# Rotary attention layer with token-shifted gated squared-ReLU feed-forward, 32 sequences

A Trainium2 kernel in raw Bass, and a series of changes to it. Each change is traced through the code, then its result is given.

The engines walk through steps b from −3 to 33 (the sync engine from −2), the middle 26 of them in a hardware loop of pairs. In one step different stages serve different sequences: loading and the first norm work on b+3, the query and key projections and the rotation on b+2, the values on b+1, attention on b, the second norm and feed-forward on b−1, and the stored output on b−2. All ordering between engines is explicit: each stage raises a semaphore a fixed number of times per sequence, and `count(per, n)` turns a place in a sequence into a threshold. At start-up the tensor engine transposes seven weights into PSUM banks of `d_ps`, `st_ps`, `s_ps` and `pv_ps`. The vector engine splits six of them into `w_hi` and `w_lo`, copies `u`, and raises `wT_done` once per weight, after which those banks serve the layer itself.

## The inputs

The reference program's inputs, by name, type and shape:

~~~text
L0_attn_x: float32 [32, 512, 256]
L0_attn_Wq: float32 [256, 256]
L0_attn_Wk: float32 [256, 256]
L0_attn_Wv: float32 [256, 256]
L0_attn_Wu: float32 [256, 256]
L0_attn_bu: float32 [256]
L0_ffn_W_r: float32 [256, 256]
L0_ffn_W_k: float32 [256, 256]
L0_ffn_W_v: float32 [256, 256]
L0_ffn_mu_r: float32 [256]
L0_ffn_mu_k: float32 [256]
~~~

## The kernel

This version passes the check below. Parts that the changes do not touch are left out, as marked.

~~~python
from contextlib import ExitStack
import concourse.bass as bass
from concourse import mybir
ALU = mybir.AluOpType
ACT = mybir.ActivationFunctionType
AX = mybir.AxisListType
F32 = mybir.dt.float32
F32R = mybir.dt.float32r
BF16 = mybir.dt.bfloat16
P = 128
B, T, C = 32, 512, 256
H, D = 16, 16
HALF = D // 2
CB = C // P
TC = T // P
GH = 4
NG = H // GH
UNITS = NG * TC
SCORES = UNITS * GH
LEAD = 7
COPIES = 6
SROWS = COPIES * D
MROWS = 3
VW = D + 1
SLOTS = 2
EPS = 1e-5
FIRST, LAST = -3, B + 1
LOOP_FROM, LOOP_PAIRS = 2, 13
CONSTS = 7
LOOP_TO = LOOP_FROM + 2 * LOOP_PAIRS
class Seq:
    def __init__(self, add, i=None):
        self.add, self.i = add, i
    def plus(self, d):
        return Seq(self.add + d, self.i)
    def active(self):
        return self.i is not None or 0 <= self.add < B
    def index(self, eng):
        return self.add if self.i is None else eng.snap(self.i * 2 + self.add)
    def has(self, per, n):
        return self.i is not None or per * self.add + n > 0
    def count(self, per, n):
        if self.i is None:
            return min(max(per * self.add + n, 0), per * B)
        return self.i * (2 * per) + (per * self.add + n)
def layer_kernel(nc, x, wq, wk, wv, wu, bu, w_r, w_k, w_v, mu_r, mu_k, cos_t, sin_t, out):
    scratch = nc.dram_tensor("parts_scratch", [2, 2, 3 * D, H * T], BF16)
    with ExitStack() as ctx:
        def sb(name, shape, dt=F32):
            return ctx.enter_context(nc.sbuf_tensor(name, shape, dt))
        def sem(name):
            return ctx.enter_context(nc.semaphore(name))
        ident = sb("ident", [P, P])
        WEIGHTS = ("q", "k", "v", "u", "r", "fk", "fv")
# ... lines 55 to 70 left out
        mv1 = sb("mv1", [P, TC, 2])
        rs1 = sb("rs1", [P, TC])
        nm1 = sb("nm1", [P, TC])
        ve1 = sb("ve1", [P, TC])
        mean1 = sb("mean1", [P, TC])
        rope_t = sb("rope_t", [P, 2, T])
        rot = sb("rot", [P, 2, 2, T])
# ... lines 78 to 101 left out
        st_ps = ctx.enter_context(nc.psum_tensor("st_ps", [P, 2, T], F32))
        s_ps = ctx.enter_context(nc.psum_tensor("s_ps", [P, 2, T], F32))
        pv_ps = ctx.enter_context(nc.psum_tensor("pv_ps", [P, 2, T], F32))
        d_ps = ctx.enter_context(nc.psum_tensor("d_ps", [P, 2, T], F32))
        w_qk_in, w_in, c_in, ident_ok, const_ok = sem("w_qk_in"), sem("w_in"), sem("c_in"), sem("ident_ok"), sem("const_ok")
        wT_ready, w_hi_done, wT_done = sem("wT_ready"), sem("w_hi_done"), sem("wT_done")
        x_in, xres_in, parts_out, stack_in = sem("x_in"), sem("xres_in"), sem("parts_out"), sem("stack_in")
        mrow_in, attn_in, out_stored = sem("mrow_in"), sem("attn_in"), sem("out_stored")
# ... lines 110 to 120 left out
        max_done, msplit = sem("max_done"), sem("msplit")
        ln1_stat, ln2_stat = sem("ln1_stat"), sem("ln2_stat")
        ln1_scale, ln2_scale = sem("ln1_scale"), sem("ln2_scale")
        norm_step, attn_done = sem("norm_step"), sem("attn_done")
        res_done, gated = sem("res_done"), sem("gated")
# ... lines 126 to 130 left out
        JOBS = [("V", 1, 0, v_done, 2, 1), ("V", 1, 1, v_done, 2, 2), ("M", 0, 1, msplit, 16, 6),
# ... lines 132 to 140 left out
        NUMBER = {(name, n): k for k, (name, _, n, *_) in enumerate(JOBS)}
        BANK = {job: k % 2 for job, k in NUMBER.items()}
        DENSE = ["V0", "V1", "XT", "WU0", "WU1", "Q0", "Q1", "YT", "K0", "K1", "FK0", "FK1", "R0", "R1", "O0", "O1"]
        MAX_T = {1: (0, 1), 5: (0, 2), 9: (0, 3), 13: (1, 0)}
# ... lines 145 to 155 left out
        def weight_bank(w):
            return (d_ps, st_ps, s_ps, pv_ps)[w // 2][:, w % 2, :]
        def steps(eng, body, first=FIRST):
            for b in range(first, LOOP_FROM):
                body(Seq(b), b % 2)
            with eng.Fori(0, LOOP_PAIRS) as i:
                for par in range(2):
                    body(Seq(LOOP_FROM + par, i), par)
            for b in range(LOOP_TO, LAST + 1):
                body(Seq(b), b % 2)
        def first(s):
            return s.i is None and s.add == 0
        def row_max_at(b, u):
            h = u + LEAD
            return (b, h) if h < H else (b.plus(1), h - H)
# ... lines 171 to 184 left out
            def carry_wait(b):
                if b.i is not None:
                    sp.sem_inc(sp_passed, 1)
            def step(b, par):
                def store_out():
                    s = b.plus(-2)
                    if s.active():
                        n = s.index(sp)
                        sp.wait_ge(out_done, s.count(2, 2))
                        carry_wait(b)
                        sp.dma_start(out[n].rearrange("(c p) d -> p c d", p=P),
                                     gate[:, :, :]).then_inc(out_stored, 16)
# ... lines 197 to 227 left out
                def move_max(s, g):
                    if not s.active():
                        return
                    sp.wait_ge(msplit, s.count(16, 4 * g + 4))
                    dst = q_st[(s.add) % 2]
                    for m in range(MROWS):
                        sp.dma_start(dst[SROWS + m:SROWS + m + 1, g * GH:(g + 1) * GH, :]
                                     .rearrange("p h (c t) -> p (h c) t", c=TC),
                                     mparts[:, m, :]).then_inc(mrow_in, 16)
                def load_residual():
                    if b.active():
                        n = b.index(sp)
                        if b.plus(-2).has(2, 2):
                            sp.wait_ge(out_done, b.plus(-2).count(2, 2))
                        carry_wait(b)
                        sp.dma_start(y[par][:, :, :], x[n].rearrange("(c p) d -> p c d", p=P)).then_inc(xres_in, 16)
                def load_x():
                    s = b.plus(3)
                    if s.active():
                        n = s.index(sp)
                        sp.wait_ge(xT_ready, b.plus(2).count(2, 2))
                        carry_wait(b)
                        sp.dma_start(xn[:, :, :], x[n].rearrange("(c p) d -> p c d", p=P)).then_inc(x_in, 16)
                def store_parts(s, half, t):
                    if s.active():
                        sp.wait_ge(sub2, s.count(2, t + 1))
                        carry_wait(b)
                        if s.plus(-2).has(96, 96):
                            sp.wait_ge(stack_in, s.plus(-2).count(96, 96))
                        sp.dma_start(scratch[half, t].rearrange("(k r i) (h c) -> (i h) (k r) c", k=3, r=2, h=H),
                                     parts[:, t, :, :, :].rearrange("p k r c -> p (k r) c")).then_inc(parts_out, 16)
# ... lines 259 to 275 left out
        def _(pool):
# ... lines 277 to 283 left out
            def step(b, par):
                def finish():
                    s = b.plus(-2)
                    if s.active():
                        for n in range(2):
                            pool.wait_ge(gated, s.count(2, n + 1))
                            t = gate[:, 2 * n:2 * n + 2, :]
                            nc.gpsimd.tensor_tensor(t, t, y[par][:, 2 * n:2 * n + 2, :], ALU.add).then_inc(out_done, 1)
                def add_bu():
                    s = b.plus(-1)
                    if s.active():
                        pool.wait_ge(xres_in, s.count(16, 16))
                        nc.gpsimd.tensor_tensor(y[1 - par][:, :, :], y[1 - par][:, :, :],
                                                bu_sb[:, :].rearrange("p (a c) -> p a c", a=1)
                                                .to_broadcast([P, TC, C]), ALU.add).then_inc(bu_added, 1)
                def rope_mults(t, r):
                    s = b.plus(2)
                    if s.active() and not first(s):
                        k = 6 * t + 2 * r
                        pool.wait_ge(qk_done, s.count(4, 2 * t + r + 1))
                        if r == 0:
                            if s.plus(-1).has(2, t + 1):
                                pool.wait_ge(sub2, s.plus(-1).count(2, t + 1))
                            nc.gpsimd.tensor_tensor(rot[:, t, 1, :], rope_t[:, 0, :], sin_sb[:, :],
                                                    ALU.mult).then_inc(rope_step, 1)
                            nc.gpsimd.tensor_tensor(rot[:, t, 0, :], rope_t[:, 0, :], cos_sb[:, :],
                                                    ALU.mult).then_inc(rope_step, 1)
                        else:
                            pool.wait_ge(rope_step, s.count(12, k))
                            nc.gpsimd.tensor_tensor(rope_t[:, 0, :], rope_t[:, 1, :], cos_sb[:, :],
                                                    ALU.mult).then_inc(rope_step, 1)
                            pool.wait_ge(rope_step, s.count(12, k + 1))
                            nc.gpsimd.tensor_tensor(rope_t[:, 1, :], rope_t[:, 1, :], sin_sb[:, :],
                                                    ALU.mult).then_inc(rope_step, 1)
                def rope_sums(t):
                    s = b.plus(2)
                    if s.active() and not first(s):
                        pool.wait_ge(rope_step, s.count(12, 6 * t + 3))
                        nc.gpsimd.tensor_tensor(rot[:, t, 1, :], rot[:, t, 1, :], rope_t[:, 0, :],
                                                ALU.add).then_inc(rope_step, 1)
                        pool.wait_ge(rope_step, s.count(12, 6 * t + 4))
                        nc.gpsimd.tensor_tensor(rot[:, t, 0, :], rot[:, t, 0, :], rope_t[:, 1, :],
                                                ALU.subtract).then_inc(rope_step, 1)
                def rest1(t):
                    s = b.plus(2)
                    if s.active() and not first(s):
                        pool.wait_ge(hi_done, s.count(2, t + 1))
                        nc.gpsimd.tensor_tensor(rot[:, t, :, :], rot[:, t, :, :], parts[:, t, 0, :, :],
                                                ALU.subtract).then_inc(sub1, 1)
                def rest2(t):
                    s = b.plus(2)
                    if s.active() and not first(s):
                        pool.wait_ge(lo_done, s.count(2, t + 1))
                        nc.gpsimd.tensor_tensor(parts[:, t, 2, :, :], rot[:, t, :, :], parts[:, t, 1, :, :],
                                                ALU.subtract).then_inc(sub2, 1)
                def difference(o):
                    s = b.plus(-1)
                    if s.active():
                        pool.wait_ge(ynT_done, s.count(2, o + 1))
                        if s.plus(-1).has(2, o + 1):
                            pool.wait_ge(r_lo_done, s.plus(-1).count(2, o + 1))
                        nc.gpsimd.tensor_tensor(xrT[:, o, :], ynT[:, o, 1:T + 1], ynT[:, o, 0:T],
                                                ALU.subtract).then_inc(diff_done, 1)
                def low_r(o):
                    s = b.plus(-1)
                    if s.active():
                        pool.wait_ge(r_hi_done, s.count(2, o + 1))
                        nc.gpsimd.tensor_tensor(r_lo[:, o, :], xrT[:, o, :], r_hi[:, o, :],
                                                ALU.subtract).then_inc(r_lo_done, 1)
                def low_f(k, o):
                    s = b.plus(-1)
                    if s.active():
                        pool.wait_ge(f_hi_done, s.count(4, 2 * k + o + 1))
                        nc.gpsimd.tensor_tensor(f_lo[:, o, :], mixT[:, o, :], f_hi[:, o, :],
                                                ALU.subtract).then_inc(f_lo_done, 1)
                def scales(s, n, stat, scale, ve, mean, rs, nm):
                    if s.active():
                        a, z = 2 * n, 2 * n + 2
                        pool.wait_ge(stat, s.count(6, 3 * n + 3))
                        nc.gpsimd.tensor_tensor(rs[:, a:z], ve[:, a:z], mhalf[:, :], ALU.pow).then_inc(scale, 1)
                        pool.wait_ge(scale, s.count(4, 2 * n + 1))
                        nc.gpsimd.tensor_tensor(nm[:, a:z], mean[:, a:z], rs[:, a:z], ALU.mult).then_inc(scale, 1)
                def square(o):
                    s = b.plus(-1)
                    if s.active():
                        pool.wait_ge(relu_done, s.count(2, o + 1))
                        nc.gpsimd.tensor_tensor(mixT[:, o, :], mixT[:, o, :], mixT[:, o, :], ALU.mult).then_inc(ksq_done, 1)
                finish()
                add_bu()
                for n in range(2):
                    scales(b.plus(-1), n, ln2_stat, ln2_scale, ve2, mean2, rs2, nm2)
                rope_mults(0, 0)
                rope_mults(0, 1)
                rope_sums(0)
                difference(0)
                difference(1)
                low_f(0, 0)
                low_f(0, 1)
                rope_mults(1, 0)
                low_r(0)
                low_r(1)
                rope_mults(1, 1)
                square(0)
                for n in range(2):
                    scales(b.plus(3), n, ln1_stat, ln1_scale, ve1, mean1, rs1, nm1)
                rest1(0)
                square(1)
                low_f(1, 0)
                low_f(1, 1)
                rope_sums(1)
                rest2(0)
                rest1(1)
                rest2(1)
            step(Seq(FIRST), FIRST % 2)
            for n in range(2):
                pool.wait_ge(const_ok, 2 * n + 1)
                nc.gpsimd.memset(v_ext[n][:, :, :], 1.0).then_inc(const_ok, 1)
                pool.wait_ge(const_ok, 2 * n + 2)
                nc.gpsimd.memset(k_st[n][SROWS:SROWS + MROWS, :, :], 1.0).then_inc(const_ok, 1)
            pool.wait_ge(const_ok, 5)
            nc.gpsimd.memset(ynT[:, :, 0:1], 0.0).then_inc(const_ok, 1)
            pool.wait_ge(const_ok, 6)
            pool.wait_ge(c_in, 16 * CONSTS)
            steps(pool, step, FIRST + 1)
        @block.scalar
        def _(act):
            def step(b, par):
                def v_evac(n):
                    s = b.plus(1)
                    if s.active():
                        act.wait_ge(v_ready, s.count(2, n + 1))
                        if b.plus(-1).has(UNITS, UNITS):
                            act.wait_ge(pv_done, b.plus(-1).count(UNITS, UNITS))
                        nc.scalar.activation(
                            v_ext[1 - par][:, 2 * n:2 * n + 2, 0:H * VW].rearrange("p c (h d) -> p c h d", h=H)[:, :, :, 0:D],
                            d_ps[:, BANK["V", n], :].rearrange("p (c h d) -> p c h d", c=2, h=H), ACT.Copy).then_inc(v_done, 1)
                def xT_evac(n):
                    s = b.plus(2)
                    if s.active():
                        act.wait_ge(xT_ready, s.count(2, n + 1))
                        if s.plus(-1).has(2, 2):
                            act.wait_ge(v_ready, s.plus(-1).count(2, 2))
                        nc.scalar.activation(xnT_hi[:, n, :], d_ps[:, BANK["XT", n], :], ACT.Copy).then_inc(xnT_done, 1)
                def yT_evac(n):
                    s = b.plus(-1)
                    if s.active():
                        act.wait_ge(yT_ready, s.count(2, n + 1))
                        if s.plus(-1).has(4, 4):
                            act.wait_ge(shift_done, s.plus(-1).count(4, 4))
                        nc.scalar.activation(ynT[:, n, 1:T + 1], d_ps[:, BANK["YT", n], :], ACT.Copy).then_inc(ynT_done, 1)
                def norm1(n):
                    s = b.plus(3)
                    if s.active():
                        act.wait_ge(ln1_scale, s.count(4, 2 * n + 2))
                        for c in (2 * n, 2 * n + 1):
                            nc.scalar.activation(xn[:, c, :], xn[:, c, :], ACT.Identity, scale=rs1[:, c:c + 1],
                                                 bias=nm1[:, c:c + 1]).then_inc(xn_done, 1)
                def norm2(n):
                    s = b.plus(-1)
# ... lines 443 to 447 left out
                            nc.scalar.activation(yn[:, c, :], y[1 - par][:, c, :], ACT.Identity, scale=rs2[:, c:c + 1],
                                                 bias=nm2[:, c:c + 1]).then_inc(yn_done, 1)
                def qk_evac(t, r):
                    s = b.plus(2)
                    if s.active():
                        act.wait_ge(qk_ready, s.count(4, 2 * t + r + 1))
                        if s.has(12, 6 * t):
                            act.wait_ge(rope_step, s.count(12, 6 * t))
                        nc.scalar.activation(rope_t[:, r, :], d_ps[:, BANK["QK"[t], r], :],
                                             ACT.Copy).then_inc(qk_done, 1)
                def high(t):
                    s = b.plus(2)
                    if s.active():
                        act.wait_ge(rope_step, s.count(12, 6 * t + 6))
                        if s.plus(-1).has(32, 32):
                            act.wait_ge(parts_out, s.plus(-1).count(32, 32))
                        nc.scalar.activation(parts[:, t, 0, :, :], rot[:, t, :, :], ACT.Copy).then_inc(hi_done, 1)
                def middle(t):
                    s = b.plus(2)
                    if s.active():
                        act.wait_ge(sub1, s.count(2, t + 1))
                        nc.scalar.activation(parts[:, t, 1, :, :], rot[:, t, :, :], ACT.Copy).then_inc(lo_done, 1)
                def relu(n):
                    s = b.plus(-1)
                    if s.active():
                        act.wait_ge(k_ready, s.count(2, n + 1))
                        act.wait_ge(f_lo_done, s.count(4, n + 1))
                        nc.scalar.activation(mixT[:, n, :], d_ps[:, BANK["FK", n], :], ACT.Relu).then_inc(relu_done, 1)
                def high_r(o):
                    s = b.plus(-1)
                    if s.active():
                        act.wait_ge(shift_done, s.count(4, 3 + o))
                        if s.plus(-1).has(2, 2):
                            act.wait_ge(r_ready, s.plus(-1).count(2, 2))
                        nc.scalar.activation(r_hi[:, o, :], xrT[:, o, :], ACT.Copy).then_inc(r_hi_done, 1)
                def high_f(k, o):
                    s = b.plus(-1)
                    if not s.active():
# ... lines 486 to 492 left out
                        act.wait_ge(k_ready, s.count(2, 2))
                    nc.scalar.activation(f_hi[:, o, :], mixT[:, o, :], ACT.Copy).then_inc(f_hi_done, 1)
                def tanh(n):
                    s = b.plus(-1)
                    if s.active():
                        act.wait_ge(r_ready, s.count(2, n + 1))
                        if s.has(16, 0):
                            act.wait_ge(out_stored, s.count(16, 0))
                        nc.scalar.activation(gate[:, 2 * n:2 * n + 2, :].rearrange("p c d -> p (c d)"),
                                             d_ps[:, BANK["R", n], :], ACT.Tanh, scale=0.5).then_inc(tanh_done, 1)
                extras = {(0, 3): [(v_evac, 0)], (1, 3): [(v_evac, 1)], (2, 2): [(xT_evac, 0)],
                          (2, 3): [(xT_evac, 1)], (5, 0): [(norm2, 0)], (5, 3): [(qk_evac, 0, 0)],
                          (6, 0): [(norm2, 1)], (6, 3): [(qk_evac, 0, 1)], (7, 2): [(yT_evac, 0)],
                          (7, 3): [(yT_evac, 1)], (8, 3): [(qk_evac, 1, 0)], (9, 0): [(high_f, 0, 0)],
                          (9, 1): [(high_f, 0, 1)], (9, 2): [(high, 0)], (9, 3): [(qk_evac, 1, 1)],
                          (10, 3): [(relu, 0)], (10, 0): [(high_r, 0)], (10, 1): [(high_r, 1)],
                          (11, 3): [(relu, 1)], (12, 0): [(high_f, 1, 0)], (12, 3): [(tanh, 0)],
                          (13, 0): [(high_f, 1, 1)], (13, 1): [(middle, 0)], (13, 3): [(tanh, 1)],
                          (14, 0): [(norm1, 0)], (14, 2): [(high, 1)], (15, 0): [(norm1, 1)],
                          (15, 3): [(middle, 1)]}
                for u in range(UNITS):
                    for j in range(GH):
                        if b.active():
                            n = GH * u + j
                            act.wait_ge(st_ready, b.count(SCORES, n + 1))
                            if j == 0:
                                if b.has(UNITS, u - SLOTS + 1):
                                    act.wait_ge(pv_done, b.count(UNITS, u - SLOTS + 1))
                            nc.scalar.activation(probs[:, u % SLOTS, j, :], st_ps[:, n % 2, :], ACT.Exp,
                                                 scale=float(D) ** -0.5).then_inc(exp_done, 1)
                        for f, *args in extras.get((u, j), []):
                            f(*args)
            steps(act, step)
        @block.vector
        def _(dve):
            def turned_weight(w, name):
                dve.wait_ge(wT_ready, w + 1)
                src = weight_bank(w).rearrange("p (o i c) -> p o i c", o=CB, i=CB)
                scale = 0.5 if name == "fv" else 1.0
                def places(tile):
                    for o in range(CB):
                        for i in range(CB):
                            if name in ("q", "k"):
                                yield (src[:, o, i, :].rearrange("p (h i r) -> p r i h", i=HALF, r=2),
                                       tile[:, i, :].rearrange("p (r i h) -> p r i h", r=2, h=H)[:, :, :, o * 8:o * 8 + 8])
                            else:
                                yield src[:, o, i, :], tile[:, i, o * P:(o + 1) * P]
                if name == "u":
                    for block, dst in places(wuT):
                        ins = nc.vector.tensor_copy(dst, block)
                    ins.then_inc(wT_done, 1)
                    return
                for block, dst in places(w_hi[name]):
                    nc.vector.tensor_scalar(dst, block, scale, None, ALU.mult).then_inc(w_hi_done, 1)
                dve.wait_ge(w_hi_done, 4 * (w - (w > WEIGHTS.index("u"))) + 4)
                for (block, dst), (_, high) in zip(places(w_lo[name]), places(w_hi[name])):
                    for r in range(2) if name in ("q", "k") else (slice(None),):
                        ins = nc.vector.scalar_tensor_tensor(out=dst[:, r], in0=block[:, r], scalar=scale,
                                                             in1=high[:, r], op0=ALU.mult, op1=ALU.subtract)
                ins.then_inc(wT_done, 1)
            def step(b, par):
                def row_max(u, qc):
                    s, h = row_max_at(b, u)
                    if s.active():
                        n = h * TC + qc
                        dve.wait_ge(s_ready, s.count(SCORES, n + 1))
                        nc.vector.tensor_reduce(mx[:, n:n + 1], s_ps[:, n % 2, :], AX.X, ALU.max).then_inc(max_done, 1)
                def split_max(s, g, half):
# ... lines 561 to 571 left out
                    else:
# ... lines 573 to 575 left out
                        nc.vector.tensor_tensor(mparts[:, 2, :], mres[:, :], mparts[:, 1, :],
                                                ALU.subtract).then_inc(msplit, 1)
                def normalise(s, g, stage):
                    if not s.active():
                        return
                    blocks = sums[:, :].rearrange("p (k r) -> p k r", r=32)
                    if stage == 0:
# ... lines 583 to 585 left out
                        nc.vector.transpose(sums[:, :], pv_ps[:, g % 2, :]).then_inc(norm_step, 1)
                    elif stage == 1:
                        dve.wait_ge(norm_step, s.count(3 * NG, 3 * g + 1))
                        nc.vector.reciprocal(inv[:, :], blocks[:, :, D]).then_inc(norm_step, 1)
# ... lines 590 to 607 left out
                def layer_stats(s, n, stage, done, src, stats, mv, ve, nm, used):
# ... lines 609 to 624 left out
                    nc.vector.tensor_scalar(nm[:, a:z], mv[:, a:z, 0], -1.0, None, ALU.mult).then_inc(done, 1)
                def stats1_of(n, stage):
                    s = b.plus(3)
                    if s.active():
                        if stage == 0:
                            dve.wait_ge(x_in, s.count(16, 16))
                        layer_stats(s, n, stage, ln1_stat, xn, stats1, mv1, ve1, mean1, xn_done)
                def stats2_of(n, stage):
                    s = b.plus(-1)
                    if s.active():
                        if stage == 0:
                            dve.wait_ge(res_done, s.count(2, n + 1))
                        layer_stats(s, n, stage, ln2_stat, y[1 - par], stats2, mv2, ve2, mean2, yn_done)
                def split_xnT(n):
                    s = b.plus(2)
                    if s.active():
                        dve.wait_ge(xnT_done, s.count(2, n + 1))
                        nc.vector.tensor_tensor(xnT_lo[:, n, :], d_ps[:, BANK["XT", n], :], xnT_hi[:, n, :],
                                                ALU.subtract).then_inc(xnT_split, 1)
# ... lines 644 to 654 left out
                def gate_v(s, n):
                    if s.active():
                        dve.wait_ge(o_ready, s.count(2, n + 1))
                        dve.wait_ge(tanh_done, s.count(2, n + 1))
                        t = gate[:, 2 * n:2 * n + 2, :].rearrange("p c d -> p (c d)")
                        nc.vector.scalar_tensor_tensor(out=t, in0=t, scalar=1.0, in1=d_ps[:, BANK["O", n], :],
                                                       op0=ALU.add, op1=ALU.mult).then_inc(gated, 1)
                def first_rope(t):
                    if not first(b.plus(2)):
                        return
                    k = 6 * t
# ... lines 666 to 677 left out
                def first_rest(t, part):
                    if not first(b.plus(2)):
                        return
                    if part == 0:
                        dve.wait_ge(hi_done, t + 1)
                        nc.vector.tensor_tensor(rot[:, t, :, :], rot[:, t, :, :], parts[:, t, 0, :, :],
                                                ALU.subtract).then_inc(sub1, 1)
                    else:
                        dve.wait_ge(lo_done, t + 1)
                        nc.vector.tensor_tensor(parts[:, t, 2, :, :], rot[:, t, :, :], parts[:, t, 1, :, :],
                                                ALU.subtract).then_inc(sub2, 1)
                prev, nxt = b.plus(-1), b.plus(1)
                extras = {(1, 0): [(normalise, prev, 3, 0)], (1, 1): [(normalise, prev, 3, 1)],
                          (1, 2): [(normalise, prev, 3, 2)],
                          (2, 0): [(split_max, b, 1, 0)], (2, 1): [(split_max, b, 1, 1)],
                          (2, 3): [(split_xnT, 0)], (3, 0): [(split_xnT, 1)], (3, 3): [(residual, 0)],
                          (4, 0): [(stats2_of, 0, 0)], (4, 1): [(stats2_of, 0, 1)],
                          (4, 3): [(residual, 1)], (5, 0): [(stats2_of, 1, 0)], (5, 1): [(stats2_of, 1, 1)],
                          (6, 0): [(split_max, b, 2, 0)], (6, 1): [(split_max, b, 2, 1)],
                          (7, 0): [(stats1_of, 0, 0)], (7, 2): [(stats1_of, 0, 1)], (7, 3): [(stats1_of, 1, 0)],
                          (5, 3): [(normalise, b, 0, 0)], (6, 2): [(normalise, b, 0, 1)],
                          (6, 3): [(normalise, b, 0, 2)],
                          (8, 3): [(shift, 1, 0)], (9, 0): [(shift, 1, 1)],
                          (9, 2): [(shift, 0, 0)], (9, 3): [(shift, 0, 1)],
                          (10, 0): [(split_max, b, 3, 0)], (10, 1): [(split_max, b, 3, 1)],
                          (10, 3): [(stats1_of, 1, 1)],
                          (11, 0): [(normalise, b, 1, 0)], (11, 1): [(normalise, b, 1, 1)],
                          (11, 3): [(normalise, b, 1, 2)],
                          (13, 0): [(normalise, b, 2, 0)], (13, 1): [(normalise, b, 2, 1)],
                          (13, 2): [(normalise, b, 2, 2)],
                          (14, 0): [(split_max, nxt, 0, 0)], (14, 1): [(split_max, nxt, 0, 1)],
                          (14, 3): [(gate_v, prev, 0)], (15, 3): [(gate_v, prev, 1)]}
                if first(b.plus(2)):
                    extras[4, 0] = [(first_rope, 0), (first_rope, 1), (first_rest, 0, 0)]
                    extras[8, 0] = [(first_rest, 0, 1), (first_rest, 1, 0), (first_rest, 1, 1)]
                    extras.update({(10, 3): [], (7, 3): [(stats1_of, 1, 0), (stats1_of, 1, 1)]})
                for u in range(UNITS):
                    for qc in range(TC):
                        row_max(u, qc)
                        for f, *args in extras.get((u, qc), []):
                            f(*args)
            step(Seq(FIRST), FIRST % 2)
            for w in range(2):
                turned_weight(w, WEIGHTS[w])
            dve.wait_ge(c_in, 16 * CONSTS)
            step(Seq(FIRST + 1), (FIRST + 1) % 2)
            for w in range(2, 7):
                turned_weight(w, WEIGHTS[w])
            steps(dve, step, FIRST + 2)
        @block.tensor
        def _(pe):
            pe.wait_ge(ident_ok, 2)
            pe.wait_ge(w_qk_in, 16 * 2)
            for w in range(7):
                if w == 2:
                    pe.wait_ge(w_in, 16 * 5)
                src = probs[:, w // GH, w % GH, :].rearrange("p (o c) -> p o c", o=CB)
                for o in range(CB):
                    for i in range(CB):
                        ins = nc.tensor.transpose(weight_bank(w)[:, (o * CB + i) * P:(o * CB + i + 1) * P],
                                                  src[:, o, i * P:(i + 1) * P], ident[:, :])
                ins.then_inc(wT_ready, 1)
            pe.wait_ge(wT_done, 2)
            def step(b, par):
                def score_T(u, j):
                    if not b.active():
                        return
                    g, c = divmod(u, TC)
                    n, h = GH * u + j, GH * g + j
                    if c == 0 and j == 0:
                        pe.wait_ge(mrow_in, b.count(48 * NG, 48 * (g + 1)))
                    if b.has(SCORES, n - 1):
                        pe.wait_ge(exp_done, b.count(SCORES, n - 1))
                    nc.tensor.matmul(st_ps[:, n % 2, :], k_st[par][0:SROWS + MROWS, h, c * P:(c + 1) * P],
                                     q_st[par][0:SROWS + MROWS, h, :], start=True, stop=True).then_inc(st_ready, 1)
                def score(u, qc):
                    s, h = row_max_at(b, u)
                    if not s.active():
                        return
                    n, half = h * TC + qc, s.add % 2
                    if n == 0:
                        pe.wait_ge(stack_in, s.count(96, 96))
                    if s.has(SCORES, n - 1):
                        pe.wait_ge(max_done, s.count(SCORES, n - 1))
                    nc.tensor.matmul(s_ps[:, n % 2, :], q_st[half][0:SROWS, h, qc * P:(qc + 1) * P],
                                     k_st[half][0:SROWS, h, :], start=True, stop=True).then_inc(s_ready, 1)
                def values(s, half, u):
                    if not s.active():
                        return
                    g, c = divmod(u, TC)
                    pe.wait_ge(exp_done, s.count(SCORES, GH * (u + 1)))
                    if u == 0:
                        pe.wait_ge(v_done, s.count(2, 2))
                    if c == 0 and s.has(3 * NG, 3 * g - 5):
                        pe.wait_ge(norm_step, s.count(3 * NG, 3 * g - 5))
                    for j in range(GH):
                        h = GH * g + j
                        ins = nc.tensor.matmul(pv_ps[32 * j:32 * j + 32, g % 2, :], v_ext[half][:, c, VW * h:VW * h + 32],
                                               probs[:, u % SLOTS, j, :], start=(c == 0), stop=(c == TC - 1))
                    ins.then_inc(pv_done, 1)
                def open_bank(name, n):
                    free = bank_reader(b, NUMBER[name, n])
                    if free is not None:
                        pe.wait_ge(free[0], free[1])
                    return d_ps[:, BANK[name, n], :]
                def row_max_T(s, g):
                    if not s.active():
                        return
                    pe.wait_ge(max_done, s.count(SCORES, GH * TC * (g + 1)))
                    w = GH * TC
                    bank = open_bank("M", g)
                    nc.tensor.transpose(bank[0:w, 0:P], mx[:, g * w:(g + 1) * w], ident[:, :]).then_inc(mt_ready, 1)
                def turn(s, name, n, src, src_done, done):
                    if not s.active():
                        return
                    bank = open_bank(name, n)
                    pe.wait_ge(src_done, s.count(4, 4))
                    for c in range(TC):
                        ins = nc.tensor.transpose(bank[:, c * P:(c + 1) * P], src[:, c, n * P:(n + 1) * P], ident[:, :])
                    ins.then_inc(done, 1)
                def products(bank, w, x, first, last):
                    for k, (a, z) in enumerate(((0, 0), (0, 1), (1, 0))):
                        ins = nc.tensor.matmul(bank, w[a], x[z], start=first and k == 0, stop=last and k == 2)
                    return ins
                def channel_rows(s, name, n, i, w, src, src_done, per, k, done):
# ... lines 803 to 805 left out
                    if i == 0:
                        pe.wait_ge(src_done, s.count(per, k))
                    ins = products(bank, [t[:, i, n * P:(n + 1) * P] for t in w], [t[:, i, :] for t in src],
                                   i == 0, i == CB - 1)
                    if i == CB - 1:
                        ins.then_inc(done, 1)
                def token_rows(s, name, n, m, w, src, src_done, per, k, done):
# ... lines 813 to 815 left out
                    if m == 0:
                        pe.wait_ge(src_done, s.count(per, k))
                    c = 2 * n + m
                    for i in range(CB):
# ... lines 820 to 828 left out
                def weight(name):
                    return w_hi[name], w_lo[name]
                def dense(u, half):
                    name = DENSE[u]
                    prev = b.plus(-1)
                    if name == "XT":
                        turn(b.plus(2), "XT", half, xn, xn_done, xT_ready)
                    elif name == "YT":
                        turn(prev, "YT", half, yn, yn_done, yT_ready)
                    elif name[:-1] in ("Q", "K"):
                        channel_rows(b.plus(2), name[0], int(name[1]), half,
                                     weight(name[0].lower()), (xnT_hi, xnT_lo), xnT_split, 2, 2, qk_ready)
                    elif name[:-1] == "FK":
                        channel_rows(prev, "FK", int(name[-1]), half, weight("fk"), (f_hi, f_lo), f_lo_done, 4, 2, k_ready)
                    elif name[:-1] == "V":
                        token_rows(b.plus(1), "V", int(name[-1]), half, weight("v"), (xnT_hi, xnT_lo),
                                   xnT_split, 2, 2, v_ready)
                    elif name[:-1] == "WU":
                        token_rows(prev, "WU", int(name[-1]), half, wuT, attnT, attn_in, 64 * NG, 64 * NG, wu_ready)
                    elif name[:-1] == "R":
                        token_rows(prev, "R", int(name[-1]), half, weight("r"), (r_hi, r_lo), r_lo_done, 2, 2, r_ready)
                    elif name[:-1] == "O":
                        token_rows(prev, "O", int(name[-1]), half, weight("fv"), (f_hi, f_lo), f_lo_done, 4, 4, o_ready)
                for u in range(UNITS):
                    for j in range(GH):
                        score_T(u, j)
                        score(u, j)
                        if j in (1, 2):
                            dense(u, j - 1)
                    if u == 0:
                        values(b.plus(-1), 1 - par, UNITS - 1)
                    else:
                        values(b, par, u - 1)
                    if u in MAX_T:
                        d, g = MAX_T[u]
                        row_max_T(b.plus(d), g)
            for b in range(FIRST, -1):
                step(Seq(b), b % 2)
            pe.wait_ge(wT_done, 7)
            pe.wait_ge(const_ok, 6)
            steps(pe, step, -1)
_INS = ["L0_attn_x", "L0_attn_Wq", "L0_attn_Wk", "L0_attn_Wv", "L0_attn_Wu", "L0_attn_bu",
        "L0_ffn_W_r", "L0_ffn_W_k", "L0_ffn_W_v", "L0_ffn_mu_r", "L0_ffn_mu_k"]
def kernel(**inputs):
    import numpy as np
    import concourse.bacc as bacc
    from concourse.bass_utils import run_bass_kernel_spmd
    half = C // 2
    theta = (np.float32(1.0) / np.float32(10000.0) ** (np.arange(half, dtype=np.float32) / np.float32(half))).astype(np.float32)
    angle = np.arange(T, dtype=np.float32)[None, :] * theta[:, None]
    order = np.arange(half).reshape(H, HALF).T.reshape(-1)
    tables = {"cos": np.cos(angle)[order].astype(np.float32), "sin": np.sin(angle)[order].astype(np.float32)}
    nc = bacc.Bacc("TRN2", target_bir_lowering=False, num_devices=1)
    arrays, args = {}, []
    for name, a in [(n, inputs[n]) for n in _INS] + list(tables.items()):
        a = np.ascontiguousarray(a)
        arrays[f"in_{name}_dram"] = a
        args.append(nc.dram_tensor(f"in_{name}_dram", a.shape, mybir.dt.from_np(a.dtype), kind="ExternalInput").ap())
    args.append(nc.dram_tensor("out_0_dram", (B, T, C), F32, kind="ExternalOutput").ap())
# ... lines 888 to 891 left out
~~~

## The check

Each version is built for the chip and then run in the instruction-level simulator with its race detector on. The run must end, and the outputs must be finite and agree with the reference within bounds. A version can fail by a data race (a PSUM bank conflict among them), a semaphore race, a deadlock, NaN or inf, wrong values, a read of memory that it has not written, or a refusal by the build. The simulator fills memory that was never written with NaN and refuses most reads of bytes that still belong to an earlier tile.

## Change 1, to the kernel above

This one passes the check and is taken as given; later changes start from it.

~~~diff
--- before.py
+++ after.py
@@ -330,8 +330,7 @@
                         pool.wait_ge(hi_done, s.count(2, t + 1))
                         nc.gpsimd.tensor_tensor(rot[:, t, :, :], rot[:, t, :, :], parts[:, t, 0, :, :],
                                                 ALU.subtract).then_inc(sub1, 1)
-                def rest2(t):
-                    s = b.plus(2)
+                def rest2(s, t):
                     if s.active() and not first(s):
                         pool.wait_ge(lo_done, s.count(2, t + 1))
                         nc.gpsimd.tensor_tensor(parts[:, t, 2, :, :], rot[:, t, :, :], parts[:, t, 1, :, :],
@@ -370,6 +369,7 @@
                         nc.gpsimd.tensor_tensor(mixT[:, o, :], mixT[:, o, :], mixT[:, o, :], ALU.mult).then_inc(ksq_done, 1)
                 finish()
                 add_bu()
+                rest2(b.plus(1), 1)
                 for n in range(2):
                     scales(b.plus(-1), n, ln2_stat, ln2_scale, ve2, mean2, rs2, nm2)
                 rope_mults(0, 0)
@@ -391,9 +391,8 @@
                 low_f(1, 0)
                 low_f(1, 1)
                 rope_sums(1)
-                rest2(0)
+                rest2(b.plus(2), 0)
                 rest1(1)
-                rest2(1)
             step(Seq(FIRST), FIRST % 2)
             for n in range(2):
                 pool.wait_ge(const_ok, 2 * n + 1)
@@ -462,8 +461,7 @@
                         if s.plus(-1).has(32, 32):
                             act.wait_ge(parts_out, s.plus(-1).count(32, 32))
                         nc.scalar.activation(parts[:, t, 0, :, :], rot[:, t, :, :], ACT.Copy).then_inc(hi_done, 1)
-                def middle(t):
-                    s = b.plus(2)
+                def middle(s, t):
                     if s.active():
                         act.wait_ge(sub1, s.count(2, t + 1))
                         nc.scalar.activation(parts[:, t, 1, :, :], rot[:, t, :, :], ACT.Copy).then_inc(lo_done, 1)
@@ -507,9 +505,13 @@
                           (9, 1): [(high_f, 0, 1)], (9, 2): [(high, 0)], (9, 3): [(qk_evac, 1, 1)],
                           (10, 3): [(relu, 0)], (10, 0): [(high_r, 0)], (10, 1): [(high_r, 1)],
                           (11, 3): [(relu, 1)], (12, 0): [(high_f, 1, 0)], (12, 3): [(tanh, 0)],
-                          (13, 0): [(high_f, 1, 1)], (13, 1): [(middle, 0)], (13, 3): [(tanh, 1)],
-                          (14, 0): [(norm1, 0)], (14, 2): [(high, 1)], (15, 0): [(norm1, 1)],
-                          (15, 3): [(middle, 1)]}
+                          (13, 0): [(high_f, 1, 1)], (13, 3): [(tanh, 1)],
+                          (14, 0): [(middle, b.plus(2), 0)], (14, 2): [(norm1, 0)],
+                          (15, 0): [(high, 1)], (15, 2): [(norm1, 1)], (1, 0): [(middle, b.plus(1), 1)]}
+                if first(b.plus(2)):
+                    extras[15, 3] = [(middle, b.plus(2), 1)]
+                elif first(b.plus(1)):
+                    del extras[1, 0]
                 for u in range(UNITS):
                     for j in range(GH):
                         if b.active():
@@ -694,15 +696,15 @@
                           (4, 0): [(stats2_of, 0, 0)], (4, 1): [(stats2_of, 0, 1)],
                           (4, 3): [(residual, 1)], (5, 0): [(stats2_of, 1, 0)], (5, 1): [(stats2_of, 1, 1)],
                           (6, 0): [(split_max, b, 2, 0)], (6, 1): [(split_max, b, 2, 1)],
-                          (7, 0): [(stats1_of, 0, 0)], (7, 2): [(stats1_of, 0, 1)], (7, 3): [(stats1_of, 1, 0)],
+                          (7, 1): [(stats1_of, 0, 0)], (7, 3): [(stats1_of, 0, 1)],
                           (5, 3): [(normalise, b, 0, 0)], (6, 2): [(normalise, b, 0, 1)],
                           (6, 3): [(normalise, b, 0, 2)],
                           (8, 3): [(shift, 1, 0)], (9, 0): [(shift, 1, 1)],
                           (9, 2): [(shift, 0, 0)], (9, 3): [(shift, 0, 1)],
                           (10, 0): [(split_max, b, 3, 0)], (10, 1): [(split_max, b, 3, 1)],
-                          (10, 3): [(stats1_of, 1, 1)],
-                          (11, 0): [(normalise, b, 1, 0)], (11, 1): [(normalise, b, 1, 1)],
-                          (11, 3): [(normalise, b, 1, 2)],
+                          (11, 0): [(stats1_of, 1, 0)], (11, 2): [(stats1_of, 1, 1)],
+                          (12, 0): [(normalise, b, 1, 0)], (12, 1): [(normalise, b, 1, 1)],
+                          (12, 2): [(normalise, b, 1, 2)],
                           (13, 0): [(normalise, b, 2, 0)], (13, 1): [(normalise, b, 2, 1)],
                           (13, 2): [(normalise, b, 2, 2)],
                           (14, 0): [(split_max, nxt, 0, 0)], (14, 1): [(split_max, nxt, 0, 1)],
@@ -710,18 +712,18 @@
                 if first(b.plus(2)):
                     extras[4, 0] = [(first_rope, 0), (first_rope, 1), (first_rest, 0, 0)]
                     extras[8, 0] = [(first_rest, 0, 1), (first_rest, 1, 0), (first_rest, 1, 1)]
-                    extras.update({(10, 3): [], (7, 3): [(stats1_of, 1, 0), (stats1_of, 1, 1)]})
+                    extras[7, 3] += extras.pop((11, 0)) + extras.pop((11, 2))
                 for u in range(UNITS):
                     for qc in range(TC):
                         row_max(u, qc)
                         for f, *args in extras.get((u, qc), []):
                             f(*args)
             step(Seq(FIRST), FIRST % 2)
-            for w in range(2):
+            for w in range(4):
                 turned_weight(w, WEIGHTS[w])
             dve.wait_ge(c_in, 16 * CONSTS)
             step(Seq(FIRST + 1), (FIRST + 1) % 2)
-            for w in range(2, 7):
+            for w in range(4, 7):
                 turned_weight(w, WEIGHTS[w])
             steps(dve, step, FIRST + 2)
         @block.tensor
~~~

## Change 2, on top of change 1

~~~diff
--- before.py
+++ after.py
@@ -384,12 +384,12 @@
                 low_r(1)
                 rope_mults(1, 1)
                 square(0)
-                for n in range(2):
-                    scales(b.plus(3), n, ln1_stat, ln1_scale, ve1, mean1, rs1, nm1)
+                scales(b.plus(3), 0, ln1_stat, ln1_scale, ve1, mean1, rs1, nm1)
                 rest1(0)
                 square(1)
                 low_f(1, 0)
                 low_f(1, 1)
+                scales(b.plus(3), 1, ln1_stat, ln1_scale, ve1, mean1, rs1, nm1)
                 rope_sums(1)
                 rest2(b.plus(2), 0)
                 rest1(1)
@@ -696,23 +696,23 @@
                           (4, 0): [(stats2_of, 0, 0)], (4, 1): [(stats2_of, 0, 1)],
                           (4, 3): [(residual, 1)], (5, 0): [(stats2_of, 1, 0)], (5, 1): [(stats2_of, 1, 1)],
                           (6, 0): [(split_max, b, 2, 0)], (6, 1): [(split_max, b, 2, 1)],
-                          (7, 1): [(stats1_of, 0, 0)], (7, 3): [(stats1_of, 0, 1)],
+                          (7, 3): [(stats1_of, 0, 0)], (8, 0): [(stats1_of, 0, 1)],
                           (5, 3): [(normalise, b, 0, 0)], (6, 2): [(normalise, b, 0, 1)],
                           (6, 3): [(normalise, b, 0, 2)],
                           (8, 3): [(shift, 1, 0)], (9, 0): [(shift, 1, 1)],
                           (9, 2): [(shift, 0, 0)], (9, 3): [(shift, 0, 1)],
                           (10, 0): [(split_max, b, 3, 0)], (10, 1): [(split_max, b, 3, 1)],
-                          (11, 0): [(stats1_of, 1, 0)], (11, 2): [(stats1_of, 1, 1)],
-                          (12, 0): [(normalise, b, 1, 0)], (12, 1): [(normalise, b, 1, 1)],
-                          (12, 2): [(normalise, b, 1, 2)],
+                          (11, 0): [(normalise, b, 1, 0)], (11, 1): [(normalise, b, 1, 1)],
+                          (11, 2): [(normalise, b, 1, 2)],
+                          (12, 0): [(stats1_of, 1, 0)], (12, 2): [(stats1_of, 1, 1)],
                           (13, 0): [(normalise, b, 2, 0)], (13, 1): [(normalise, b, 2, 1)],
                           (13, 2): [(normalise, b, 2, 2)],
                           (14, 0): [(split_max, nxt, 0, 0)], (14, 1): [(split_max, nxt, 0, 1)],
                           (14, 3): [(gate_v, prev, 0)], (15, 3): [(gate_v, prev, 1)]}
                 if first(b.plus(2)):
                     extras[4, 0] = [(first_rope, 0), (first_rope, 1), (first_rest, 0, 0)]
+                    extras[7, 3] += extras.pop((8, 0)) + extras.pop((12, 0)) + extras.pop((12, 2))
                     extras[8, 0] = [(first_rest, 0, 1), (first_rest, 1, 0), (first_rest, 1, 1)]
-                    extras[7, 3] += extras.pop((11, 0)) + extras.pop((11, 2))
                 for u in range(UNITS):
                     for qc in range(TC):
                         row_max(u, qc)
@@ -759,6 +759,8 @@
                     n, half = h * TC + qc, s.add % 2
                     if n == 0:
                         pe.wait_ge(stack_in, s.count(96, 96))
+                        if first(s):
+                            pe.wait_ge(wT_done, 7)
                     if s.has(SCORES, n - 1):
                         pe.wait_ge(max_done, s.count(SCORES, n - 1))
                     nc.tensor.matmul(s_ps[:, n % 2, :], q_st[half][0:SROWS, h, qc * P:(qc + 1) * P],
@@ -866,7 +868,7 @@
                         row_max_T(b.plus(d), g)
             for b in range(FIRST, -1):
                 step(Seq(b), b % 2)
-            pe.wait_ge(wT_done, 7)
+            pe.wait_ge(wT_done, 4)
             pe.wait_ge(const_ok, 6)
             steps(pe, step, -1)
 _INS = ["L0_attn_x", "L0_attn_Wq", "L0_attn_Wk", "L0_attn_Wv", "L0_attn_Wu", "L0_attn_bu",
~~~

The change moves `stats1_of` later and `normalise` earlier, splits Pool's two `scales` calls, and lowers a `wT_done` wait to 4 with a wait for 7 before the first `score`. Two things are to be checked: whether the first sequence's step issues all `stats1_of` stages before the `first_rest` calls that depend on them, and whether `wT_done` at 4 covers everything used before that `score`.

In step −2, `extras[7, 3]` holds `(stats1_of, 0, 0)` and takes what is popped from `(8, 0)`, `(12, 0)` and `(12, 2)`, the other three stages. Only then is `extras[8, 0]` set to the `first_rest` calls. `first_rest(1, 0)` waits for `hi_done` 2, from ACT's `(15, 0)`, behind `norm1(0)` and `ln1_scale` 6. `first_rest(1, 1)` waits for `lo_done` 2, from `(15, 3)`, behind `norm1(1)` and `ln1_scale` 8. Pool's two `scales` calls raise these from `ln1_stat` 9 and 12. The calls between them do nothing there, because sequence 0 is first and sequence −3 inactive. Every stage is queued ahead of its dependants.

`wT_done` 4 means `q`, `k`, `v` and `u`. In step −1, `row_max_at` first yields sequence 0 at u = 9. Before that, `dense` runs `V0` and `V1` for sequence 0 and `XT`, `Q0`, `Q1` and `K0` for sequence 1, all in `d_ps`. Jobs of b and b−1 are inactive. `s_ps`, holding `r` and `fk`, is first written behind the wait for 7; `pv_ps`, holding `fv`, follows in step 0.

Verdict: it passes the check.

Result: the version passed the check.

## Change 3, on top of change 1

~~~diff
--- before.py
+++ after.py
@@ -723,7 +723,7 @@
                 turned_weight(w, WEIGHTS[w])
             dve.wait_ge(c_in, 16 * CONSTS)
             step(Seq(FIRST + 1), (FIRST + 1) % 2)
-            for w in range(4, 7):
+            for w in range(2, 7):
                 turned_weight(w, WEIGHTS[w])
             steps(dve, step, FIRST + 2)
         @block.tensor
@@ -759,6 +759,8 @@
                     n, half = h * TC + qc, s.add % 2
                     if n == 0:
                         pe.wait_ge(stack_in, s.count(96, 96))
+                        if first(s):
+                            pe.wait_ge(wT_done, 7)
                     if s.has(SCORES, n - 1):
                         pe.wait_ge(max_done, s.count(SCORES, n - 1))
                     nc.tensor.matmul(s_ps[:, n % 2, :], q_st[half][0:SROWS, h, qc * P:(qc + 1) * P],
@@ -866,7 +868,7 @@
                         row_max_T(b.plus(d), g)
             for b in range(FIRST, -1):
                 step(Seq(b), b % 2)
-            pe.wait_ge(wT_done, 7)
+            pe.wait_ge(wT_done, 4)
             pe.wait_ge(const_ok, 6)
             steps(pe, step, -1)
 _INS = ["L0_attn_x", "L0_attn_Wq", "L0_attn_Wk", "L0_attn_Wv", "L0_attn_Wu", "L0_attn_bu",
~~~

The change starts the second `turned_weight` loop at 2 again, lowers the tensor engine's `wT_done` wait to 4, and adds a wait for 7 before the first `score`. Two things are to be checked: whether each `w_hi_done` threshold covers the `w_hi` writes of its own call, and whether `wT_done` at 4 and 7 guarantees that the weights and PSUM banks used next are settled.

In the version it starts from, the first loop covers weights 0 to 3, so `w_hi_done` is 12 when the second loop repeats `v`. That call's four writes will make 16, yet it waits for 12, so its reads of `w_hi["v"]` are not covered. This is a fault, but those reads come after the call's first write, which already breaks a rule.

`wT_done` is 4 once the first loop ends, before vector step −2. The tensor engine's wait then no longer holds it out of step −1, where `dense` at u = 0 and 1 runs `V0` and `V1` for sequence 0 and reads `w_hi["v"]` through `weight("v")`. The repeated `v` call adds only `dve.wait_ge(wT_ready, w + 1)` before it writes that tile, a count of 3 that the start-up transposes raised. Neither this wait nor vector step −2, which in the starting version runs before tensor step −1 may begin, covers the `V` matmuls, so the write races with their reads. The values written are the same, so this overwrite would not harm a chip.

Counts 5, 6 and 7 are now `v`, `u` and `r`. The wait at the first `score` can thus also pass with `fk` and `fv` unfinished, but only at u = 9.

Verdict: it fails with a data race.

Result: the version failed with a data race.

~~~text
RaceCondition: Single-core race (core 0)
WRITE(w_hi_v) without proper synchronization with prior op READ(w_hi_v) which is PE instruction #81, but this WRITE is only synchronized with PE instructions through #60.
Prior Instruction I-6493 :  PE Matmult out=[dt.float32@d_ps_set+768:[[1024, 128], [1, 256]]] in=[dt.float32r@w_hi_v_set:[[512, 128], [1, 256]], dt.float32r@xnT_lo_set+384:[[1024, 128], [1, 128]]] start_tensor_calc=False stop_tensor_calc=False tile_size=(128, 128) tile_position=(0, 0) 
[cut]
~~~

## Change 4, on top of change 1

~~~diff
--- before.py
+++ after.py
@@ -759,6 +759,8 @@
                     n, half = h * TC + qc, s.add % 2
                     if n == 0:
                         pe.wait_ge(stack_in, s.count(96, 96))
+                        if first(s):
+                            pe.wait_ge(wT_done, 7)
                     if s.has(SCORES, n - 1):
                         pe.wait_ge(max_done, s.count(SCORES, n - 1))
                     nc.tensor.matmul(s_ps[:, n % 2, :], q_st[half][0:SROWS, h, qc * P:(qc + 1) * P],
@@ -866,7 +868,7 @@
                         row_max_T(b.plus(d), g)
             for b in range(FIRST, -1):
                 step(Seq(b), b % 2)
-            pe.wait_ge(wT_done, 7)
+            pe.wait_ge(wT_done, 4)
             pe.wait_ge(const_ok, 6)
             steps(pe, step, -1)
 _INS = ["L0_attn_x", "L0_attn_Wq", "L0_attn_Wk", "L0_attn_Wv", "L0_attn_Wu", "L0_attn_bu",
~~~

The change lowers the tensor engine's `wT_done` wait before its main steps from 7 to 4 and waits for 7 at the first sequence's first `score`. Two things are to be checked: whether every weight and PSUM bank touched before that `score` is covered by `wT_done` at 4, and whether the vector engine can bring `wT_done` to 7 without needing anything issued after that wait.

`wT_done` rises in the order q, k, v, u, r, fk, fv, so 4 covers the first four, including the reads of both banks of `d_ps` and of `st_ps`. In step −1, `row_max_at` returns sequence 0 from u = 9, where u + `LEAD` is 16. The `dense` jobs up to u = 8 that are active are `V0`, `V1`, `XT`, `Q0`, `Q1` and `K0`; they use `v`, `q` and `k` and write `d_ps`. Up to that u, `score_T`, `values` and `row_max_T` return at once, since b is −1. `s_ps` still holds `r` and `fk`, and its first write is the `score` behind the new wait. `pv_ps` with `fv` is first written in step 0. Nothing is used early.

The vector engine's last three calls wait for `wT_ready` 5, 6 and 7, raised by the start-up transposes, and for `w_hi_done` 16, 20 and 24, raised by their own writes. In the version it starts from, all of tensor step −1 stood behind the wait for 7. Whatever the vector engine needs was therefore issued before step −1, and still precedes the later wait.

Verdict: it passes the check.

Result: the version passed the check.
